# A change to a kernel

A Trainium2 kernel in Tile for eight cores. Each change is traced through the code before it is run; then its result is given, and at the end why.

## The reference

~~~python
import numpy as np
import jax
import jax.numpy as jnp
def _softmax(x, axis=-1):
    return jax.nn.softmax(x, axis=axis)
def _gelu(x):
    return jax.nn.gelu(x, approximate=True)
def _silu(x):
    return jax.nn.silu(x)
def _sigmoid(x):
    return jax.nn.sigmoid(x)
def _layernorm(x, axis=-1, eps=1e-05):
    m = jnp.mean(x, axis=axis, keepdims=True)
    v = jnp.var(x, axis=axis, keepdims=True)
    return (x - m) / jnp.sqrt(v + eps)
def _scatter_add(tgt, idx, src, axis=0):
    return tgt.at[idx].add(src)
def _segment_sum(src, seg, n):
    return jax.ops.segment_sum(src, seg, n)
kernel_name = 'mk_recurrent_d1_jaxref_r2_63b9a3'
def setup_float32(seed: int=0):
    np.random.seed(seed)
    _w = jnp.asarray
    def _L0_attn_setup():
        import jax, jax.numpy as jnp
        import numpy as np
        import math
        B, L, D, N = (8, 2048, 512, 16)
        key = jax.random.key(0)
        k1, k2, k3, k4, k5, k6 = jax.random.split(key, 6)
        return {'x': jax.random.normal(k1, (B, L, D), dtype=jnp.float32), 'delta': jax.random.normal(k2, (D, N, 1), dtype=jnp.float32), 'alpha': jax.random.normal(k3, (D, N, 1), dtype=jnp.float32), 'beta': jax.random.normal(k4, (D, N, 1), dtype=jnp.float32), 'gamma': jax.random.normal(k5, (D, N), dtype=jnp.float32), 'omega': jax.random.normal(k6, (D,), dtype=jnp.float32)}
    _L0_attn_in = _L0_attn_setup()
    def _L0_ffn_setup():
        import jax, jax.numpy as jnp
        import numpy as np
        D_MODEL = 512
        NUM_EXPERTS = 8
        TOP_K = 2
        key = jax.random.key(0)
        ks = jax.random.split(key, 5)
        scale = 1.0 / np.sqrt(D_MODEL)
        x = jax.random.normal(ks[0], (4, 1024, D_MODEL), dtype=jnp.float32)
        We = jax.random.uniform(ks[1], (NUM_EXPERTS, D_MODEL, D_MODEL), jnp.float32, -scale, scale)
        be = jax.random.uniform(ks[2], (NUM_EXPERTS, D_MODEL), jnp.float32, -scale, scale)
        Wg = jax.random.uniform(ks[3], (NUM_EXPERTS, D_MODEL), jnp.float32, -scale, scale)
        bg = jax.random.uniform(ks[4], (NUM_EXPERTS,), jnp.float32, -scale, scale)
        return {'x': x, 'We': We, 'be': be, 'Wg': Wg, 'bg': bg}
    _L0_ffn_in = _L0_ffn_setup()
    _d = {'L0_attn_x': _L0_attn_in['x'], 'L0_attn_delta': _L0_attn_in['delta'], 'L0_attn_alpha': _L0_attn_in['alpha'], 'L0_attn_beta': _L0_attn_in['beta'], 'L0_attn_gamma': _L0_attn_in['gamma'], 'L0_attn_omega': _L0_attn_in['omega'], 'L0_ffn_We': _L0_ffn_in['We'], 'L0_ffn_be': _L0_ffn_in['be'], 'L0_ffn_Wg': _L0_ffn_in['Wg'], 'L0_ffn_bg': _L0_ffn_in['bg']}
    _x0 = _d['L0_attn_x']
    _d['L0_attn_x'] = jax.random.normal(jax.random.fold_in(jax.random.key(0), 1), (2, 4096, 512), dtype=_x0.dtype)
    del _x0
    return _d
def reference_float32(L0_attn_x, L0_attn_delta, L0_attn_alpha, L0_attn_beta, L0_attn_gamma, L0_attn_omega, L0_ffn_We, L0_ffn_be, L0_ffn_Wg, L0_ffn_bg):
    def _L0_attn_ref(x, delta, alpha, beta, gamma, omega):
        import jax, jax.numpy as jnp
        import numpy as np
        import math
        B, L, D, N = (8, 2048, 512, 16)
        b, l, d = x.shape
        n_state = gamma.shape[-1]
        scale = math.sqrt(1.0 / n_state)
        residual = x * omega
        xt = jnp.swapaxes(x, -1, -2)
        p = jax.nn.sigmoid(delta)
        a = jax.nn.sigmoid(alpha)
        q = 1.0 - p * a
        t = jnp.arange(l, dtype=x.dtype)
        vander = t[None, None, :] * jnp.log(q)
        kernel = p * beta * jnp.exp(vander)
        k = jnp.einsum('dnl,dn->dl', kernel, gamma * scale)
        n_fft = 2 * l
        k_f = jnp.fft.rfft(k, n=n_fft)
        x_f = jnp.fft.rfft(xt, n=n_fft)
        out = jnp.fft.irfft(x_f * k_f, n=n_fft)[..., :l]
        return jnp.swapaxes(out, -1, -2) + residual
    def _L0_ffn_ref(x, We, be, Wg, bg):
        import jax, jax.numpy as jnp
        import numpy as np
        D_MODEL = 512
        NUM_EXPERTS = 8
        TOP_K = 2
        B, S, D = x.shape
        xf = x.reshape(-1, D)
        gate_logits = xf @ Wg.T + bg
        topk_vals, topk_idx = jax.lax.top_k(gate_logits, TOP_K)
        gate_w = jax.nn.softmax(topk_vals, axis=-1)
        all_out = jnp.einsum('nd,ehd->neh', xf, We) + be
        sel = jnp.take_along_axis(all_out, topk_idx[:, :, None], axis=1)
        out = jnp.sum(sel * gate_w[:, :, None], axis=1)
        return out.reshape(B, S, D)
    x = L0_attn_x
    xn = _layernorm(x, axis=-1)
    s = _L0_attn_ref(xn, L0_attn_delta, L0_attn_alpha, L0_attn_beta, L0_attn_gamma, L0_attn_omega)
    g = _silu(_L0_ffn_ref(xn, L0_ffn_We, L0_ffn_be, L0_ffn_Wg, L0_ffn_bg))
    x = x + s * g
    return x
_drawn_inputs = setup_float32
def setup_float32(seed=0):
    import zlib
    import numpy as np
    out = dict(_drawn_inputs(seed))
    spreads = {}
    factors = {'L0_ffn_be': 4.592}
    for name, (base, spread) in spreads.items():
        noise = np.random.default_rng([zlib.crc32(name.encode()), seed]).standard_normal(out[name].shape)
        drawn = base * np.exp(spread * noise) if base else spread * noise
        out[name] = jnp.asarray(drawn.astype(out[name].dtype))
    for name, factor in factors.items():
        out[name] = (out[name] * factor).astype(out[name].dtype)
    return out
def setup_inputs():
    return {k: jnp.asarray(v).astype(jnp.bfloat16) for k, v in setup_float32(0).items()}
def reference(**inputs):
    out = reference_float32(**{k: v.astype(jnp.float32) for k, v in inputs.items()})
    return jax.tree.map(lambda v: v.astype(jnp.bfloat16), out)
~~~

## The kernel

This version passes the check below. Lines that stand in the diff are not repeated here, as marked.

~~~python
import contextlib
from concourse import bass, mybir
from concourse.kernels.custom_comms.operand import DstId, remote_transfer
from concourse.libnrt import (
    PhysicalAddress,
    get_dma_mask_from_physical,
    logical_to_physical_core_id,
)
G = [list(range(8))]
BF = mybir.dt.bfloat16
F32 = mybir.dt.float32
ACT = mybir.ActivationFunctionType
OP = mybir.AluOpType
AX = mybir.AxisListType
EIGHT = ("core_a", "core_b", "hbm")
def input_shard_spec():
    return {
        "L0_attn_x": ("core_a", ("core_b", "hbm"), None),
        "L0_attn_delta": (EIGHT, None, None),
        "L0_attn_alpha": (EIGHT, None, None),
        "L0_attn_beta": (EIGHT, None, None),
        "L0_attn_gamma": (EIGHT, None),
        "L0_attn_omega": (EIGHT,),
        "L0_ffn_We": (EIGHT, None, None),
    }
def kernel(tc, ins, outs):
    nc = tc.nc
    x_d = ins["L0_attn_x"]
    we_d = ins["L0_ffn_We"]
    out = outs[0]
    with contextlib.ExitStack() as st:
        st.enter_context(nc.allow_non_contiguous_dma(reason="small parameter loads"))
        pool = st.enter_context(tc.sbuf_pool(name="sbuf", bufs=1))
        ov_ = st.enter_context(tc.sbuf_pool(name="overlay", bufs=1))
        ov2 = st.enter_context(tc.sbuf_pool(name="overlay2", bufs=1))
        rot = st.enter_context(tc.sbuf_pool(name="rot", bufs=3))
        psT = st.enter_context(tc.psum_pool(name="psT", bufs=3))
        psM = st.enter_context(tc.psum_pool(name="psM", bufs=2))
        psC = st.enter_context(tc.psum_pool(name="psC", bufs=2))
        psX = st.enter_context(tc.psum_pool(name="psX", bufs=1))
        dpool = st.enter_context(tc.tile_pool(name="dram", bufs=1, space=bass.MemoryType.DRAM))
        xs = pool.tile([128, 8, 512], BF, name="xs")
        xv = x_d.rearrange("a (t p) d -> p (a t) d", p=128)
        wn = ov_.tile([128, 4, 512], BF, name="wn", offset=61440)
        arf = pool.tile([128, 128], F32, name="arf")
        flip = pool.tile([128, 128], F32, name="flip")
        msk = pool.tile([128, 2, 8], F32, name="msk")
        par = pool.tile([8, 4, 128], BF, name="par")
        wg = pool.tile([8, 512], BF, name="wg")
        idt = pool.tile([128, 128], BF, name="idt")
# ... lines 51 to 57 stand in the diff
            nc.scalar.dma_start(out=wg[:], in_=ins["L0_ffn_Wg"][:, :])
            wv = we_d.rearrange("a (t p) d -> p (a t) d", p=128)
            nc.sync.dma_start(out=wn[:, :, 0:256], in_=wv[:, :, 0:256])
            nc.sync.dma_start(out=wn[:, :, 256:512], in_=wv[:, :, 256:512])
            nc.sync.dma_start(out=bgb[:], in_=bass.AP(tensor=ins["L0_ffn_bg"][:].tensor, offset=0, ap=[[0, 128], [1, 8]]))
            nc.sync.dma_start(out=xs[:, 2:4, :], in_=xv[:, 2:4, :])
            nc.sync.dma_start(out=xs[:, 4:6, :], in_=xv[:, 4:6, :])
            for i, nm in enumerate(["L0_attn_delta", "L0_attn_alpha", "L0_attn_beta"]):
# ... lines 66 to 72 stand in the diff
        eps = pool.tile([128, 1], F32, name="eps")
        xr = ov2.tile([128, 8, 512], BF, name="xr", offset=16384)
# ... lines 75 to 81 stand in the diff
        std = pool.tile([128, 8], F32, name="std")
        rr = pool.tile([128, 2, 8], F32, name="rr")
        xT = ov2.tile([128, 4, 1024], BF, name="xT", offset=0)
        V_ = nc.vector
        def stat(*ts):
            for t in ts:
                V_.bn_stats(out=stats[:, t, :], in_=xs[:, t, :])
            for t in ts:
                V_.bn_aggr(out=mv[:, t, :], in_=stats[:, t, :])
        def rs(g):
            hs = slice(*TR[g])
# ... lines 93 to 100 stand in the diff
            if eng == 0:
                nc.scalar.copy(out=dst, in_=ps[:])
            else:
                V_.tensor_copy(out=dst, in_=ps[:])
        wt = [pool.tile([128, 512 if db < 3 else 520], BF, name="wt%d" % db) for db in range(4)]
        wall = [pool.tile([128, 8, 512 if db < 3 else 520], BF, name="wall%d" % db) for db in range(4)]
        wgT = pool.tile([128, 4, 8], BF, name="wgT")
        sw = pool.tile([128, 8], F32, name="sw")
        bc = lambda a: a.unsqueeze(2).to_broadcast([128, a.shape[1], 8])
# ... lines 110 to 115 stand in the diff
            lo, hi = TR[g]
            pl = psX.tile([128, hi - lo, 8], F32, name="px")
            gt[g]["pl"] = pl
            for t in range(lo, hi):
                for db in range(4):
                    nc.tensor.matmul(pl[:, t - lo, :], lhsT=xT[:, db, t * 128:(t + 1) * 128], rhs=wgT[:, db, :], start=db == 0, stop=db == 3)
        def negmr(g):
            hs = slice(*TR[g])
            V_.scalar_tensor_tensor(out=rr[:, 1, hs], in0=mv[:, hs, 0], scalar=-1.0, in1=rr[:, 0, hs], op0=OP.mult, op1=OP.mult)
        def offsets(g, sums):
            hs, n = slice(*TR[g]), TR[g][1] - TR[g][0]
            off = pool.tile([128, n, 8], F32, name="off%d" % g)
            gt[g]["off"] = off
            V_.tensor_tensor(out=off[:], in0=bc(mv[:, hs, 0]), in1=sums[:].unsqueeze(1).to_broadcast([128, n, 8]), op=OP.mult)
        def gates(g):
            hs, n = slice(*TR[g]), TR[g][1] - TR[g][0]
            lg = pool.tile([128, n, 16], F32, name="lg%d" % g)
# ... lines 133 to 139 stand in the diff
            if n == 2:
                for t in range(n):
                    V_.scalar_tensor_tensor(out=lg[:, t, 0:8], in0=lg[:, t, 0:8], scalar=rr[:, 0, hs.start + t:hs.start + t + 1], in1=bgb[:], op0=OP.mult, op1=OP.add)
            else:
                V_.tensor_tensor(out=l8, in0=l8, in1=bc(rr[:, 0, hs]), op=OP.mult)
                V_.tensor_tensor(out=l8, in0=l8, in1=bgb[:].unsqueeze(1).to_broadcast([128, n, 8]), op=OP.add)
            for t in range(n):
                V_.max(out=lg[:, t, 8:16], in_=lg[:, t, 0:8])
            V_.tensor_tensor(out=ex[:], in0=lg[:], in1=lg[:, :, 8:9].to_broadcast([128, n, 16]), op=OP.subtract)
            nc.scalar.activation(out=ex[:], in_=ex[:], func=ACT.Exp)
            V_.tensor_tensor(out=sel[:], in0=l8, in1=lg[:, :, 9:10].to_broadcast([128, n, 8]), op=OP.is_ge)
        def gates2(g):
            hs = slice(*TR[g])
            ex, sel, den, wr = (gt[g][k] for k in ("ex", "sel", "den", "wr"))
# ... lines 154 to 208 stand in the diff
            for h in range(2):
                V_.tensor_tensor(
                    out=xse[:, 4 * h:4 * h + 4, :, :], in0=xT[:, :, t * 128:(t + 1) * 128].unsqueeze(1).to_broadcast([128, 4, 4, 128]),
                    in1=Wb[:, 4 * h:4 * h + 4, t * 128:(t + 1) * 128].unsqueeze(2).to_broadcast([128, 4, 4, 128]), op=OP.mult)
            return xse
        def scaled_db(xse, t, db, n=1, e0=0, e1=8):
            V_.tensor_tensor(
                out=xse[:, e0:e1, db:db + n, :], in0=xT[:, db:db + n, t * 128:(t + 1) * 128].unsqueeze(1).to_broadcast([128, e1 - e0, n, 128]),
                in1=Wb[:, e0:e1, t * 128:(t + 1) * 128].unsqueeze(2).to_broadcast([128, e1 - e0, n, 128]), op=OP.mult)
        Eb = pool.tile([128, 8, 128], BF, name="Eb")
        U = pool.tile([128, 8, 128], BF, name="U")
        q128 = pool.tile([128, 8], F32, name="q128")
        dec = pool.tile([128, 8, 2, 32], F32, name="dec")
        rf = pool.tile([128, 2, 8], F32, name="rf")
        kd = dpool.tile([8, 2, 256, 4], BF, name="kd")
        Tz = ov_.tile([128, 16, 128, 4], BF, name="Tz", offset=0)
        xn = ov_.tile([128, 8, 8, 64], BF, name="xn", offset=49152)
        xc = ov2.tile([128, 8, 512], BF, name="xc", offset=8192)
        g_ = pool.tile([128, 8, 512], BF, name="g_")
        brow = pool.tile([128, 512], BF, name="brow")
        def part(ps, t, xse, dbs, lo=0, hi=512, start=False, stop=False, es=range(8)):
            for db in dbs:
                for e in es:
                    nc.tensor.matmul(ps[:, lo:hi], lhsT=xse[:, e, db, :], rhs=wall[db][:, e, lo:hi],
                                     start=start and db == dbs[0] and e == 0, stop=stop and db == dbs[-1] and e == 7)
        def bias(ps, t, lo=0, hi=512, start=False, stop=False):
            nc.tensor.matmul(ps[:, lo:hi], lhsT=wTb[:, t * 128:(t + 1) * 128], rhs=brow[:, lo:hi], start=start, stop=stop)
        def silu(ps, t, lo=0, hi=512):
            nc.scalar.activation(out=g_[:, t, lo:hi], in_=ps[:, lo:hi], func=ACT.Silu)
        def experts(t, lo=0, hi=512, xse=None):
            xse = xse or scaled(t)
            ps = psM.tile([128, 512], F32, name="pm")
            bias(ps, t, lo, hi, start=True)
            part(ps, t, xse, (0, 1, 2, 3), lo, hi, stop=True)
            silu(ps, t, lo, hi)
            return xse
        ET = mybir.EngineType
        with tc.manual_schedule(engines={ET.PE, ET.DVE, ET.Activation, ET.Pool, ET.SP}):
            P_ = nc.gpsimd
            P_.iota(idi[:, 0, :], pattern=[[1, 128]], base=0, channel_multiplier=-1)
            P_.iota(idi[:, 1, :], pattern=[[1, 128]], base=-127, channel_multiplier=1)
            P_.iota(idi[:, 2, :], pattern=[[1, 128]], base=0, channel_multiplier=0)
            P_.iota(idi[:, 3, 0:8], pattern=[[-16, 8]], base=0, channel_multiplier=1)
# ... lines 252 to 272 stand in the diff
                    nc.tensor.transpose(ps[:, hb, :], wn[:, hb, db * 128:(db + 1) * 128], idb)
                if eng == 0:
                    nc.scalar.copy(out=wt[db][:, 0:512], in_=ps[:].rearrange("p a b -> p (a b)"))
                else:
                    V_.tensor_copy(out=wt[db][:, 0:512], in_=ps[:].rearrange("p a b -> p (a b)"))
            xtrans(0, 0)
            V_.bn_stats(out=stats[:, 0, :], in_=xs[:, 0, :])
            xtrans(1, 0)
            V_.bn_stats(out=stats[:, 1, :], in_=xs[:, 1, :])
            pg = psX.tile([128, 4, 8], BF, name="px")
            for db in range(4):
                nc.tensor.transpose(pg[:, db, :], wg[:, db * 128:(db + 1) * 128], idb[0:8, 0:8])
            V_.tensor_copy(out=wgT[:], in_=pg[:])
            for t in range(2):
                V_.bn_aggr(out=mv[:, t, :], in_=stats[:, t, :])
            rs(0)
            wtrans(0, 1)
            psw = psC.tile([128, 8], F32, name="pc")
            for db in range(4):
                nc.tensor.matmul(psw[:], lhsT=ones[:], rhs=wgT[:, db, :], start=db == 0, stop=db == 3)
            offsets(0, psw)
            logits(0)
            wtrans(1)
            gates(0)
            V_.tensor_copy(out=sw[:], in_=psw[:])
            nc.scalar.dma_start(out=xs[:, 6:8, :], in_=xv[:, 6:8, :])
            wtrans(2)
# ... lines 300 to 311 stand in the diff
            def spread(i):
                for e in range(4):
                    c = 4 * (i % 2) + e
                    nc.tensor.matmul(sp[i][:, e, :], lhsT=idb[0:8, c:c + 1].to_broadcast([8, 128]), rhs=wrT[:, i // 2 * 128:i // 2 * 128 + 128], start=True, stop=True)
            def spread_out(i):
                nc.scalar.copy(out=Wb[:, 4 * (i % 2):4 * (i % 2) + 4, i // 2 * 128:i // 2 * 128 + 128], in_=sp[i][:])
            def spread_x0(i):
                for h in range(2):
                    e = 4 * i + 2 * h
                    V_.tensor_tensor(out=x0[:, e:e + 2, 0, :], in0=sp[i][:, 2 * h:2 * h + 2, :], in1=xT[:, 0, 0:128].unsqueeze(1).to_broadcast([128, 2, 128]), op=OP.mult)
            spread(0)
            spread_x0(0)
            spread(1)
            spread_x0(1)
            spread(2)
            spread(3)
            spread_out(2)
            spread_out(3)
            spread_out(0)
            spread_out(1)
            pw = psC.tile([128, 4], F32, name="pc")
            def wsums(*hbs):
                for hb in hbs:
                    for db in range(4):
                        nc.tensor.matmul(pw[:, hb:hb + 1], lhsT=wt[db][:, hb * 128:(hb + 1) * 128], rhs=ones[:, 0:1], start=db == 0, stop=db == 3)
            wsums(0, 1)
            coll0 = contextlib.ExitStack()
            cc = coll0.enter_context(tc.collective(replica_groups=G, shared_outs=[w[:] for w in wall], sems=5, stream="b"))
            cuts = [(0, 0, 256), (0, 256, 512), (1, 0, 512), (2, 0, 512), (3, 0, 520)]
            def send(i):
                db, lo, hi = cuts[i]
                return cc.remote_dma_broadcast_einops(wall[db][:, :, lo:hi], wt[db][:, lo:hi], remote_sem=cc.sems[i], repeat="R p f -> S p R f")
            incs = [send(i) for i in range(4)]
            cc.wait_inc(cc.sems[0], incs[0], acquire=[wall[0][:, :, 0:256]])
            part(p0, 0, x0, (0,), 0, 256)
            wsums(2, 3)
            V_.tensor_scalar(out=wt[3][:, 512:516], in0=pw[:], scalar1=-1.0, scalar2=None, op0=OP.mult)
            V_.scalar_tensor_tensor(out=wt[3][:, 516:520], in0=pw[:], scalar=-1.0, in1=wt[3][:, 512:516], op0=OP.mult, op1=OP.subtract)
            scaled_db(x1, 1, 0)
            def gather(t):
                P_.indirect_dma_start(out=xr[:, t, :], out_offset=None, in_=x_d[0], in_offset=bass.IndirectOffsetOnAxis(ap=rix[:, t:t + 1], axis=0))
            for t in range(3):
                gather(t)
            incs.append(send(4))
            for i, (db, lo, hi) in enumerate(cuts[1:]):
                cc.wait_inc(cc.sems[i + 1], incs[i + 1], acquire=[wall[db][:, :, lo:hi]])
            coll0.close()
            pp = psC.tile([128, 4, 8], BF, name="pc")
            for i in range(4):
                nc.tensor.transpose(pp[:, i, :], par[:, i, :], idb[0:8, 0:8])
            nc.scalar.copy(out=pr[:], in_=pp[:])
# ... lines 363 to 369 stand in the diff
            part(p1, 1, x1, (0,), start=True)
            P_.tensor_tensor(out=q[:], in0=ee[:, 0, :], in1=ee[:, 1, :], op=OP.mult)
            P_.tensor_scalar(out=q[:], in0=q[:], scalar1=-1.0, scalar2=1.0, op0=OP.mult, op1=OP.add)
            P_.tensor_tensor(out=cf[:], in0=ee[:, 0, :], in1=pr[:, 2, :], op=OP.mult)
            P_.tensor_tensor(out=cf[:], in0=cf[:], in1=pr[:, 3, :], op=OP.mult)
            P_.tensor_scalar(out=cf[:], in0=cf[:], scalar1=0.25, scalar2=None, op0=OP.mult)
            P_.tensor_tensor(out=cq[:], in0=cf[:], in1=q[:], op=OP.mult)
            for t in range(3, 8):
                gather(t)
            def powers(lo, hi):
# ... lines 380 to 389 stand in the diff
            powers(0, 5)
            for t in range(2, 8):
                V_.bn_stats(out=stats[:, t, :], in_=xs[:, t, :])
            for t in range(2, 8):
                V_.bn_aggr(out=mv[:, t, :], in_=stats[:, t, :])
            xtrans(5, 0)
            xtrans(6, 0)
# ... lines 397 to 406 stand in the diff
            negmr(0)
            negmr(1)
            part(p0, 0, x0, (1,))
            logits(1)
            gates(1)
            scaled_db(x1, 1, 2)
            gates2(1)
            part(p1, 1, x1, (1,), es=range(2))
            prr = psT.tile([128, 2, 8], F32, name="pt")
            nc.tensor.matmul(prr[:].rearrange("p a b -> p (a b)"), lhsT=flip[:], rhs=rr[:].rearrange("p a b -> p (a b)"), start=True, stop=True)
            V_.tensor_copy(out=rf[:], in_=prr[:])
            part(p1, 1, x1, (1,), es=range(2, 8))
            for t in range(8):
                V_.tensor_scalar(out=xn[:, :, t, :], in0=xr[:, t, :].rearrange("p (s c) -> p s c", c=64),
                                 scalar1=rf[:, 0, t:t + 1], scalar2=rf[:, 1, t:t + 1], op0=OP.mult, op1=OP.add)
            with tc.collective(replica_groups=G, shared_outs=[xc[:]], sems=1, stream="a") as cc:
                inc = cc.remote_dma_broadcast_einops(
                    xc[:], xn[:].rearrange("p s t c -> p s (t c)"), remote_sem=cc.sems[0], rearrange="R P S F -> S P R F")
                cc.wait_inc(cc.sems[0], inc, acquire=[xc[:]])
            vzap = Vz[:]
            for h in range(2):
                ps = psT.tile([128, 4, 128], BF, name="pt")
                for b in range(4):
                    nc.tensor.transpose(ps[:, b, :], Eb[:, 4 * h + b, :], idb)
                dst = bass.AP(tensor=vzap.tensor, offset=vzap.offset + 4096 * h, ap=[vzap.ap[0], [1024, 4], [144, 8], [1, 16]])
# ... lines 432 to 437 stand in the diff
            for d8 in range(8):
                nc.sync.dma_start(out=Uz[d8 * 16:(d8 + 1) * 16, :, d8, :], in_=U[d8 * 16:(d8 + 1) * 16, :, :])
            kdap = kd[:]
            nc.sync.dma_start(out=Tz[:], in_=bass.AP(tensor=kdap.tensor, offset=kdap.offset, ap=[[4, 128], [1024, 16], [1, 512]]))
            spread_dma(384, 1024)
            scaled_db(x0, 0, 3)
            biasrows(0)
# ... lines 445 to 462 stand in the diff
            part(p1, 1, x1, (3,), es=range(4))
            bias(p0, 0, stop=True)
            silu(p0, 0)
            part(p1, 1, x1, (3,), es=range(4, 8))
            bias(p1, 1, stop=True)
            silu(p1, 1)
            p2 = psM.tile([128, 512], F32, name="pm")
            bias(p2, 2, start=True)
            part(p2, 2, x2, (0, 1, 2))
            xcv = xc[:].rearrange("p r (t c) -> p (r t) c", c=64)
            pH = psC.tile([128, 8, 64], F32, name="pc")
            for blk in range(8):
                for d8 in range(8):
                    nc.tensor.matmul(pH[:, blk, :], lhsT=Vz[:, blk, d8, :], rhs=xcv[:, :, blk * 8 + d8], start=d8 == 0, stop=d8 == 7)
            S = pool.tile([128, 514], BF, name="S")
            V_.tensor_tensor_scan(out=S[:, 1:513], data0=dec[:].rearrange("p a b c -> p (a b c)"), data1=pH[:].rearrange("p a b -> p (a b)"),
                                  initial=0.0, op0=OP.mult, op1=OP.add)
            V_.memset(S[:, 0:512].rearrange("p (a c) -> p a c", c=32)[:, :, 0:1], 0.0)
            Sv = S[:, 0:512].rearrange("p (b k) -> p b k", k=64)
            part(p2, 2, x2, (3,), stop=True)
            x3 = scaled(3)
            ssend = ov_.tile([128, 64, 64], BF, name="ssend", offset=49152)
            for blk in range(8):
                ps = psC.tile([128, 8, 64], F32, name="pc") if blk % 2 == 0 else psT.tile([128, 8, 64], F32, name="pt")
                for d8 in range(8):
                    nc.tensor.matmul(ps[:, d8, :], lhsT=Tz[:, d8 * 2 + blk // 4, :, blk % 4], rhs=xcv[:, :, blk * 8 + d8], start=True, stop=False)
                    nc.tensor.matmul(ps[:, d8, :], lhsT=Uz[:, blk, d8, :], rhs=Sv[:, blk, :], start=False, stop=True)
                dst = ssend[:, :, blk * 8:(blk + 1) * 8].rearrange("p k c -> p c k")
                if blk in (0, 1, 2, 4, 6):
                    nc.scalar.copy(out=dst, in_=ps[:])
                else:
                    V_.tensor_copy(out=dst, in_=ps[:])
            silu(p2, 2)
        sal = ov2.tile([128, 8, 8, 64], BF, name="sal", offset=16384)
        with tc.collective(replica_groups=G, shared_outs=[sal[:]], sems=1, stream="a") as cc:
            inc = cc.remote_dma_broadcast_einops(
                sal[:].rearrange("p r t c -> p r (t c)"), ssend[:].rearrange("p (r t) c -> p r (t c)", t=8),
                remote_sem=cc.sems[0], rearrange="R P S F -> S P R F")
            cc.wait_inc(cc.sems[0], inc, acquire=[sal[:]])
        big = ov_.tile([128, 8, 8, 512], BF, name="big", offset=0)
        o = ov2.tile([128, 8, 512], BF, name="o", offset=8192)
        ov = out.rearrange("a (r t p) d -> t p (a r) d", p=128, t=8)
        pid = nc.sync.partition_id()
        with tc.collective(replica_groups=G, shared_outs=[big[:]], sems=11, stream="c") as cc:
            passed = cc.remote_sem_update_broadcast(cc.sems[10]).ins
            cc.wait_inc(cc.sems[10], passed.remote_sem_inc(), acquire=[o[:]])
            nsend = [0]
            def combine(t, lo=0, hi=512):
                k = nsend[0]
                nsend[0] += 1
                n = hi - lo
                gv = g_[:, t, lo:hi]
                V_.tensor_tensor(out=gv.rearrange("p (r c) -> p r c", c=64), in0=sal[:, lo // 64:hi // 64, t, :],
                                 in1=gv.rearrange("p (r c) -> p r c", c=64), op=OP.mult)
                V_.tensor_tensor(out=o[:, t, lo:hi], in0=gv, in1=xs[:, t, lo:hi], op=OP.add)
                for arm in tc.SwitchCoreId([mybir.EngineType.Pool], n=256):
                    rank = arm.logical % 8
                    pd = logical_to_physical_core_id(arm.logical - rank, arm.node_id_4 & 1, trn_type="TRN2")
                    pa = PhysicalAddress.from_phys(pd)
                    mask = get_dma_mask_from_physical(arm.pa.phys, pd)
                    cc.remote_dma_fused([remote_transfer(
                        dst_ids=[DstId(rid=pa.rid, pnc=pa.pnc)], dma_engine_mask=mask,
                        remote_sem=cc.sems[k].sem, src=o[:, t, lo:hi], dst=big[:, t, rank, lo:hi])])
                    if rank == 0:
                        cc.wait_inc(cc.sems[k], 96, acquire=[big[:, t, :, lo:hi]])
                with tc.If(pid == 0):
                    nc.sync.dma_start(out=ov[t][:, :, lo:hi], in_=big[:, t, :, lo:hi])
            with tc.manual_schedule(engines={ET.PE, ET.DVE, ET.Activation, ET.Pool}):
                xq = {3: x3, 4: scaled(4)}
                combine(0)
                combine(1)
                combine(2)
                for t in range(3, 6):
                    xq[t + 2] = scaled(t + 2)
                    experts(t, xse=xq[t])
                    combine(t)
                for t in range(6, 8):
                    for lo in (0, 256):
                        experts(t, lo, lo + 256, xse=xq[t])
                        combine(t, lo, lo + 256)
~~~

## The check

Each version is built for the chip and then run in the instruction-level simulator with its race detector on. The run must end, and the outputs must be finite and agree with the reference within bounds. A version can fail by a data race, a semaphore race, a deadlock, NaN or inf, wrong values, a read of memory that it has not written, or a refusal by the build. The simulator fills memory that was never written with NaN and refuses most reads of bytes that still belong to an earlier tile. Tile gives a tile its slot at its first write; tiles of one tag take their slots in the order in which the code first writes them, while other ready work may be reordered; a deadlock over slots is found when the kernel is built. The race detector takes semaphore waits and drains, with what follows from them, as order. Queue order serves between TensorE's matmuls and transposes, except in the row-tile case below; on another engine it does not order a compute instruction's write after an earlier compute instruction's read, whatever the distance. It also counts as data races, when nothing orders them, two engines on one PSUM bank and 32-partition quadrant, reads included; two matmuls from different row tiles of one tiling mode into one bank and quadrant; and two Pool instructions in which different Q7 cores both read or both write the same 16 partitions, the cores being counted from each operand's start partition. A wait on an engine's compute instruction covers its earlier compute instructions. Most reads of SBUF or PSUM bytes last written under another tensor's name are refused, padding included.

## Change 1, to the kernel above

~~~diff
--- before.py
+++ after.py
@@ -51,7 +51,7 @@
         idb = idt[:]
         bgb = pool.tile([128, 8], BF, name="bgb")
         om = pool.tile([8, 8], BF, name="om")
-        beb = pool.tile([8, 512], BF, name="beb")
+        beb = pool.tile([128, 512], BF, name="beb")
         with tc.manual_schedule(engines={mybir.EngineType.SP}):
             nc.scalar.preload_act_table_set("natural_log_exp_and_others")
             nc.sync.dma_start(out=xs[:, 0:2, :], in_=xv[:, 0:2, :])
@@ -66,7 +66,7 @@
                 nc.sync.dma_start(out=par[:, i, :], in_=ins[nm].rearrange("(b q) n o -> b (q n o)", b=8))
             nc.sync.dma_start(out=par[:, 3, :], in_=ins["L0_attn_gamma"].rearrange("(b q) n -> b (q n)", b=8))
             nc.sync.dma_start(out=om[:], in_=ins["L0_attn_omega"].rearrange("(b q) -> q b", b=8))
-            nc.sync.dma_start(out=beb[:], in_=ins["L0_ffn_be"][:, :])
+            nc.sync.dma_start(out=beb[0:8, :], in_=ins["L0_ffn_be"][:, :])
         idi = ov_.tile([128, 4, 128], mybir.dt.int32, name="idi", offset=0)
         rix = pool.tile([128, 8], mybir.dt.int32, name="rix")
         ones = pool.tile([128, 128], BF, name="ones")
@@ -75,7 +75,7 @@
         kr = pool.tile([8, 2, 256, 4], BF, name="kr")
         Vz = ov_.tile([128, 8, 8, 128], BF, name="Vz", offset=32768)
         Uz = ov_.tile([128, 8, 8, 128], BF, name="Uz", offset=16384)
-        wsr = pool.tile([128, 4, 32], BF, name="wsr")
+        wsr = pool.tile([128, 4, 128], BF, name="wsr")
         stats = pool.tile([128, 8, 6], F32, name="stats")
         mv = pool.tile([128, 8, 2], F32, name="mv")
         rstd = pool.tile([128, 8], F32, name="rstd")
@@ -93,8 +93,8 @@
             nc.scalar.activation(out=rstd[:, hs], in_=mv[:, hs, 1], func=ACT.Ln, bias=eps[:])
             nc.scalar.activation(out=rr[:, 0, hs], in_=rstd[:, hs], func=ACT.Exp, scale=-0.5)
             nc.scalar.activation(out=std[:, hs], in_=rstd[:, hs], func=ACT.Exp, scale=0.5)
-        def xtrans(t, eng):
-            ps = psT.tile([128, 4, 128], BF, name="pt")
+        def xtrans(t, eng, pool=psT):
+            ps = pool.tile([128, 4, 128], BF, name="pt" if pool is psT else "pm")
             for db in range(4):
                 nc.tensor.transpose(ps[:, db, :], xs[:, t, db * 128:(db + 1) * 128], idb)
             dst = xT[:, :, t * 128:(t + 1) * 128]
@@ -110,6 +110,8 @@
         wTb = pool.tile([128, 1024], BF, name="wTb")
         wrT = pool.tile([8, 1024], BF, name="wrT")
         Wb = pool.tile([128, 8, 1024], BF, name="Wb")
+        wr1 = ov_.tile([128, 6, 128], BF, name="wr1", offset=4096)
+        l32 = pool.tile([128, 8, 128], BF, name="l32")
         gt = [{} for _ in range(2)]
         TR = [(0, 2), (2, 8)]
         def logits(g):
@@ -133,7 +135,7 @@
             ex = pool.tile([128, n, 16], F32, name="ex%d" % g)
             sel = pool.tile([128, n, 8], F32, name="sel%d" % g)
             den = pool.tile([128, 2, n], F32, name="den%d" % g)
-            wr = pool.tile([128, n, 8], BF, name="wr%d" % g)
+            wr = pool.tile([128, n, 8], BF, name="wr0")[:] if g == 0 else wr1[:, :, 0:8]
             gt[g].update(ex=ex, sel=sel, den=den, wr=wr)
             l8 = lg[:, :, 0:8]
             V_.tensor_tensor(out=l8, in0=gt[g]["pl"][:], in1=gt[g]["off"][:], op=OP.subtract)
@@ -154,55 +156,41 @@
             V_.scalar_tensor_tensor(out=den[:, 1, :], in0=ex[:, :, 9], scalar=1.0, in1=std[:, hs], op0=OP.add, op1=OP.mult)
             V_.tensor_tensor(out=sel[:], in0=ex[:, :, 0:8], in1=sel[:], op=OP.mult)
             V_.reciprocal(out=den[:, 1, :], in_=den[:, 1, :])
-            V_.tensor_tensor(out=wr[:], in0=sel[:], in1=bc(den[:, 1, :]), op=OP.mult)
+            V_.tensor_tensor(out=wr, in0=sel[:], in1=bc(den[:, 1, :]), op=OP.mult)
         def turned(g):
             lo, hi = TR[g]
-            pw = psX.tile([8, hi - lo, 128], BF, name="px")
+            pw = psX.tile([8 if g == 0 else 128, hi - lo, 128], BF, name="px")
             for t in range(hi - lo):
-                nc.tensor.transpose(pw[:, t, :], gt[g]["wr"][:, t, :], idb)
-            V_.tensor_copy(out=wrT[:, lo * 128:hi * 128], in_=pw[:].rearrange("p a b -> p (a b)"))
-        def spread_pe(t, both=False):
-            ts = slice(t * 128, t * 128 + 128)
-            for h in range(2):
-                ps = psT.tile([128, 4, 128], F32, name="pt")
-                for e in range(4):
-                    nc.tensor.matmul(ps[:, e, :], lhsT=idb[0:8, 4 * h + e:4 * h + e + 1].to_broadcast([8, 128]), rhs=wrT[:, ts], start=True, stop=True)
-                if h == 0 or both:
-                    nc.scalar.copy(out=Wb[:, 4 * h:4 * h + 4, ts], in_=ps[:])
-                else:
-                    V_.tensor_copy(out=Wb[:, 4:8, ts], in_=ps[:])
-        def spread_dma(*cuts):
-            wd = dpool.tile([8, 640], BF, name="wd")
-            nc.sync.dma_start(out=wd[:], in_=wrT[:, 384:1024])
+                nc.tensor.transpose(pw[:, t, :], gt[0]["wr"][:, t, :] if g == 0 else wr1[:, t, :], idb)
+            V_.tensor_copy(out=wrT[:, lo * 128:hi * 128], in_=pw[0:8].rearrange("p a b -> p (a b)"))
+        wd = dpool.tile([8, 768], BF, name="wd")
+        def spread_dma(lo, hi):
             wda = wd[:]
-            for lo, hi in zip(cuts[:-1], cuts[1:]):
-                nc.sync.dma_start(out=Wb[:, :, lo:hi], in_=bass.AP(tensor=wda.tensor, offset=wda.offset + lo - 384, ap=[[0, 128], [640, 8], [1, hi - lo]]))
+            nc.sync.dma_start(out=Wb[:, :, lo:hi], in_=bass.AP(tensor=wda.tensor, offset=wda.offset + lo - 256, ap=[[0, 128], [768, 8], [1, hi - lo]]))
         def biasrows(g):
             hs, n = slice(*TR[g]), TR[g][1] - TR[g][0]
             sel, ex, den, wr = (gt[g][k] for k in ("sel", "ex", "den", "wr"))
-            l32 = pool.tile([128, n, 32], BF, name="l32%d" % g)
             lt = gt[g]["off"]
+            l3 = l32[:, hs, :]
             V_.tensor_scalar(out=den[:, 0, :], in0=ex[:, :, 9], scalar1=1.0, scalar2=None, op0=OP.add)
             V_.reciprocal(out=den[:, 0, :], in_=den[:, 0, :])
-            V_.tensor_tensor(out=l32[:, :, 0:8], in0=sel[:], in1=bc(den[:, 0, :]), op=OP.mult)
-            V_.tensor_tensor(out=lt[:], in0=wr[:], in1=bc(mv[:, hs, 0]), op=OP.mult)
-            V_.tensor_copy(out=l32[:, :, 8:24].rearrange("p t (a b) -> p t a b", a=2), in_=lt[:].unsqueeze(2).to_broadcast([128, n, 2, 8]))
-            V_.tensor_tensor(out=l32[:, :, 24:32], in0=lt[:], in1=l32[:, :, 8:16], op=OP.subtract)
-            gt[g]["l32"] = l32
+            V_.tensor_tensor(out=lt[:], in0=wr, in1=bc(mv[:, hs, 0]), op=OP.mult)
+            V_.tensor_tensor(out=l3[:, :, 0:8], in0=sel[:], in1=bc(den[:, 0, :]), op=OP.mult)
+            V_.tensor_copy(out=l3[:, :, 8:24].rearrange("p t (a b) -> p t a b", a=2), in_=lt[:].unsqueeze(2).to_broadcast([128, n, 2, 8]))
+            V_.tensor_tensor(out=l3[:, :, 24:32], in0=lt[:], in1=l3[:, :, 8:16], op=OP.subtract)
         def biasrows2(g):
             lo, hi = TR[g]
-            l32 = gt[g]["l32"]
-            pw = psC.tile([32, hi - lo, 128], BF, name="pc")
+            pw = psC.tile([128, hi - lo, 128], BF, name="pc")
             for t in range(hi - lo):
-                nc.tensor.transpose(pw[:, t, :], l32[:, t, :], idb)
-            V_.tensor_copy(out=wTb[0:32, 128 * lo:128 * hi], in_=pw[:].rearrange("p a b -> p (a b)"))
+                nc.tensor.transpose(pw[:, t, :], l32[:, lo + t, :], idb)
+            V_.tensor_copy(out=wTb[:, 128 * lo:128 * hi], in_=pw[:].rearrange("p a b -> p (a b)"))
         pr = pool.tile([128, 4, 8], F32, name="pr")
         ee = pool.tile([128, 2, 8], F32, name="ee")
         q = pool.tile([128, 8], F32, name="q")
         lq = pool.tile([128, 8], F32, name="lq")
         cf = pool.tile([128, 8], F32, name="cf")
         cq = pool.tile([128, 8], F32, name="cq")
-        mskb = pool.tile([128, 8], BF, name="mskb")
+        mskb = pool.tile([128, 128], BF, name="mskb")
         cE = ov_.tile([128, 8, 128], BF, name="cE", offset=57344)
         def scaled(t):
             xse = rot.tile([128, 8, 4, 128], BF, name="xse")
@@ -252,21 +240,24 @@
             P_.iota(rix[:], pattern=[[128, 8]], base=127, channel_multiplier=-1)
             P_.memset(ones[:], 1.0)
             P_.memset(eps[:], 1e-5)
+            P_.memset(mskb[:].bitcast(F32), 0.0)
             V_.tensor_scalar(out=idt[:], in0=idi[:, 0, :], scalar1=0, scalar2=None, op0=OP.is_equal)
             V_.tensor_scalar(out=flip[:], in0=idi[:, 1, :], scalar1=0, scalar2=None, op0=OP.is_equal)
             V_.tensor_copy(out=arf[:], in_=idi[:, 2, :])
             V_.tensor_scalar(out=msk[:, 0, :], in0=idi[:, 3, 0:8], scalar1=0, scalar2=None, op0=OP.is_ge)
             V_.tensor_scalar(out=msk[:, 1, :], in0=idi[:, 3, 0:8], scalar1=15, scalar2=None, op0=OP.is_le)
-            V_.tensor_tensor(out=mskb[:], in0=msk[:, 0, :], in1=msk[:, 1, :], op=OP.mult)
-            P_.memset(wsr[:], 0.0)
+            V_.tensor_tensor(out=mskb[:, 0:8], in0=msk[:, 0, :], in1=msk[:, 1, :], op=OP.mult)
+            P_.memset(wsr[:].rearrange("p a b -> p (a b)").bitcast(F32), 0.0)
+            P_.memset(beb[:].bitcast(F32), 0.0)
+            P_.memset(wr1[:].rearrange("p a b -> p (a b)").bitcast(F32), 0.0)
+            P_.memset(l32[:].rearrange("p a b -> p (a b)").bitcast(F32), 0.0)
             P_.memset(kr[:].rearrange("p a b c -> p (a b c)").bitcast(F32), 0.0)
             P_.memset(Vz[:].rearrange("p a b c -> p (a b c)").bitcast(F32), 0.0)
-            P_.memset(Uz[:].rearrange("p a b c -> p (a b c)").bitcast(F32), 0.0)
-            def warm(n):
-                ps = psM.tile([128, 512], F32, name="pm")
+            def warm(n, pool=psM):
+                ps = pool.tile([128, 512], F32, name="pm" if pool is psM else "pc")
                 nc.tensor.matmul(ps[:, 0:n], lhsT=ones[:], rhs=xT[:, 0, 0:128].unsqueeze(1).to_broadcast([128, n // 128, 128]), start=True, stop=True)
             def zeroed(ps):
-                nc.tensor.matmul(ps[:], lhsT=wsr[:].rearrange("p a b -> p (a b)"), rhs=ones[:].unsqueeze(1).to_broadcast([128, 4, 128]), start=True, stop=False)
+                nc.tensor.matmul(ps[:], lhsT=wsr[:, 0, :], rhs=ones[:].unsqueeze(1).to_broadcast([128, 4, 128]), start=True, stop=False)
             def wtrans(db, eng=0):
                 ps = psT.tile([128, 4, 128], BF, name="pt")
                 for hb in range(4):
@@ -300,12 +291,12 @@
             warm(256)
             wtrans(3)
             xtrans(2, 0)
-            warm(512)
+            xtrans(3, 0, psM)
             gates2(0)
             turned(0)
             p0 = psM.tile([128, 512], F32, name="pm")
             zeroed(p0)
-            warm(128)
+            warm(128, psC)
             x0 = rot.tile([128, 8, 4, 128], BF, name="xse")
             x1 = rot.tile([128, 8, 4, 128], BF, name="xse")
             sp = [psT.tile([128, 4, 128], F32, name="pt") for _ in range(3)] + [psX.tile([128, 4, 128], F32, name="px")]
@@ -363,7 +354,6 @@
             nc.scalar.activation(out=ee[:], in_=pr[:, 0:2, :], func=ACT.Exp, scale=-1.0)
             nc.scalar.activation(out=ee[:], in_=ee[:], func=ACT.Ln, bias=1.0)
             nc.scalar.activation(out=ee[:], in_=ee[:], func=ACT.Exp, scale=-1.0)
-            xtrans(3, 0)
             part(p0, 0, x0, (0,), 256, 512)
             xtrans(4, 0)
             p1 = psM.tile([128, 512], F32, name="pm")
@@ -380,10 +370,10 @@
                 for b in range(lo, hi):
                     nc.scalar.activation(out=Eb[:, b, :], in_=arf[:], func=ACT.Exp, scale=lq[:, b:b + 1])
             def taps(h):
-                ps = psC.tile([8, 4, 128], F32, name="pc")
+                ps = psC.tile([128, 4, 128], F32, name="pc")
                 nc.tensor.matmul(ps[:].rearrange("p a b -> p (a b)"), lhsT=mskb[:], rhs=cE[:, 4 * h:4 * h + 4, :].rearrange("p a b -> p (a b)"), start=True, stop=True)
-                nc.scalar.copy(out=kr[:, h, 127:255, :].rearrange("p u b -> p b u"), in_=ps[:])
-                V_.tensor_tensor(out=kr[:, h, 127, :], in0=ps[:, :, 0], in1=om[:, 4 * h:4 * h + 4], op=OP.add)
+                nc.scalar.copy(out=kr[:, h, 127:255, :].rearrange("p u b -> p b u"), in_=ps[0:8])
+                V_.tensor_tensor(out=kr[:, h, 127, :], in0=ps[0:8, :, 0], in1=om[:, 4 * h:4 * h + 4], op=OP.add)
             scaled_db(x0, 0, 1)
             scaled_db(x1, 1, 1)
             nc.scalar.activation(out=lq[:], in_=q[:], func=ACT.Ln)
@@ -397,10 +387,9 @@
             xtrans(7, 0)
             powers(5, 8)
             rs(1)
-            P_.memset(brow[:].bitcast(F32), 0.0)
-            P_.memset(wTb[:].bitcast(F32), 0.0)
             P_.tensor_tensor(out=cE[:], in0=Eb[:], in1=cf[:].unsqueeze(2).to_broadcast([128, 8, 128]), op=OP.mult)
             P_.tensor_tensor(out=U[:], in0=Eb[:], in1=cq[:].unsqueeze(2).to_broadcast([128, 8, 128]), op=OP.mult)
+            P_.memset(Uz[:].rearrange("p a b c -> p (a b c)").bitcast(F32), 0.0)
             nc.scalar.activation(out=q128[:], in_=lq[:], func=ACT.Exp, scale=128.0)
             offsets(1, sw)
             scaled_db(x0, 0, 2)
@@ -432,6 +421,8 @@
                 nc.scalar.copy(out=dst, in_=ps[:].rearrange("p b (d n) -> p b d n", n=16))
             part(p0, 0, x0, (2,))
             turned(1)
+            nc.sync.dma_start(out=wd[:], in_=wrT[:, 256:1024])
+            spread_dma(256, 384)
             taps(0)
             taps(1)
             nc.sync.dma_start(out=kd[:], in_=kr[:])
@@ -445,18 +436,17 @@
             biasrows(1)
             scaled_db(x1, 1, 3)
             part(p1, 1, x1, (2,))
-            spread_pe(2)
             V_.tensor_copy(out=wsr[:, :, 8:16], in_=wall[3][:, :, 512:516].rearrange("p e h -> p h e"))
             V_.tensor_copy(out=wsr[:, :, 16:24], in_=wall[3][:, :, 516:520].rearrange("p e h -> p h e"))
             V_.tensor_copy(out=wsr[:, :, 24:32], in_=wsr[:, :, 8:16])
             part(p0, 0, x0, (3,))
             biasrows2(0)
             biasrows2(1)
-            pb = psC.tile([32, 512], F32, name="pc")
-            nc.tensor.matmul(pb[:], lhsT=idb[0:8, 0:32], rhs=beb[:], start=True, stop=False)
+            pb = psT.tile([128, 512], F32, name="pt")
+            nc.tensor.matmul(pb[:], lhsT=idb, rhs=beb[:], start=True, stop=False)
             for hb in range(4):
                 nc.tensor.matmul(pb[:, hb * 128:(hb + 1) * 128], lhsT=wsr[:, hb, :], rhs=idb, start=False, stop=hb == 3)
-            nc.scalar.copy(out=brow[0:32, :], in_=pb[:])
+            nc.scalar.copy(out=brow[:], in_=pb[:])
             x2 = scaled(2)
             V_.tensor_copy(out=dec[:], in_=q128[:].unsqueeze(2).to_broadcast([128, 8, 64]).rearrange("p a (b c) -> p a b c", b=2))
             V_.memset(dec[:, :, :, 0:1], 0.0)
~~~

### Trace

1. Hunks in order.
 - `beb` grows from [8,512] to [128,512], and its load now writes `beb[0:8, :]`.
 - `wsr` grows to [128,4,128].
 - `xtrans` takes a pool argument (tag "pt" or "pm").
 - New `wr1` (overlay, offset 4096) and `l32` [128,8,128].
 - `gates`, `gates2` and `turned`: group 1 uses `wr1`, with a 128-row `pw` in psX.
 - `spread_pe` goes. `wd` becomes [8,768] and `spread_dma` takes one range.
 - `biasrows` and `biasrows2` use 128 columns and rows. `mskb` becomes [128,128].
 - New Pool memsets of `mskb`, `beb`, `wr1`, `l32`. The `Uz` memset moves later. `warm` takes a pool.
 - `xtrans(3, 0, psM)` replaces `warm(512)`, and `warm(128, psC)` is used.
 - `taps` runs at 128 rows. The memsets of `brow` and `wTb` go.
 - `wd` and `spread_dma(256, 384)` come after `turned(1)`. `pb` is [128,512] in psT with K=128, and `brow` is copied whole.

2. SBUF space: does the growth still fit? Bytes per partition, padded to 32.
 - xs 8192; arf, flip, msk, par, wg, idt, bgb, om 3456; beb 1024: 12672.
 - rix, ones, eps 320; kr 4096; wsr 1024; stats, mv, rstd, std, rr 384: 18496.
 - wt 4128; wall 32896; wgT and sw 96: 55616.
 - wTb 2048; wrT 2048; Wb 16384; l32 2048: 78144.
 - off, lg, ex, sel, den, wr0 1664; pr, ee, q, lq, cf, cq 320; mskb 256: 80384.
 - Eb and U 4096; q128, dec, rf 2144; g_ 8192; brow 1024; S 1056: 96896.
 - Overlays 65536 and 24576, rot 24576: 211584.
 The Trainium skill's SBUF page gives about 208 KiB usable. This fits with about 1,200 to spare.

3. `wr1` occupies overlay bytes 4096 to 5632. `idi` ends at 2048, so those two are disjoint. `Tz` covers 0 to 16384. Its DMA is written before `biasrows(1)`, which still reads `wr1` through `V_.tensor_tensor(out=lt[:], in0=wr, in1=bc(mv[:, hs, 0]), op=OP.mult)`. Can that lock? The `Tz` DMA on SP must wait for the release of `wr1`, hence for that DVE read. Behind it on SP stands `spread_dma(384, 1024)`. The DVE work ahead of the read is `scaled_db(x0, 0, 3)` (Wb columns 0 to 127) and `biasrows(0)`. Neither needs `Tz` or columns 384 and up. The wait graph has no cycle as far as exact regions go, so `Tz` is only delayed.

4. PSUM tags. The "pm" sequence is `warm(256)`, `xtrans(3)`, p0, p1. p0 takes the slot of the PE-only warm tile, and p1 needs `xtrans(3)` to be copied out by ACT, which depends on nothing later. The "pc" sequence around the change is psw, warm, pw, pp. psw is read by `V_.tensor_copy(out=sw[:], in_=psw[:])` before pw is needed. `pb` in "pt" follows tiles that have all been evacuated. Every new tile is at most one 2 KiB bank: the six-tile bf16 ones are 1536 bytes and `pb` is 2048. No slot cycle appears.

5. `turned(1)`: transposes of `wr1[:, t, :]` (128 by 128) for t = 0..5 give pw [128,6,128]. `wr1` columns 8 to 127 hold the memset zeros, and columns 0 to 7 come from `gates2(1)`, written later. The copy takes `pw[0:8]` into wrT columns 256 to 1023, and `wd` receives those 768. `spread_dma(256, 384)` reads from offset 0, and `spread_dma(384, 1024)` from offset 128 with row step 768, ending at 768. `scaled(2)` reads Wb 256 to 383 after that DMA, so the loss of `spread_pe(2)` is covered.

6. `biasrows` and `biasrows2`: `l32` is zeroed whole, then columns 0 to 31 are written for tiles 0 to 1 and 2 to 7. The transposes fill wTb columns 0 to 255 and 256 to 1023 over 128 rows, rows 32 to 127 being zero. The removed `wTb` memset is therefore not missed. The reordered `lt` product precedes the copies that use it.

7. `wsr`: zeroed whole, with columns 8 to 31 filled later. `zeroed(p0)` uses `wsr[:, 0, :]` while it is still zero, and the PE read precedes the fill in code. `mskb` is zeroed before `out=mskb[:, 0:8]` is written, so `taps` rows 8 to 127 are zero and unread. The `Uz` memset still precedes the `Uz` DMAs in code.

8. `beb`: who writes it, and in what order? The load `nc.sync.dma_start(out=beb[0:8, :], in_=ins["L0_ffn_be"][:, :])` stands in the first SP block. Much later, inside the second `manual_schedule` block, Pool runs `P_.memset(beb[:].bitcast(F32), 0.0)`. It covers all 128 partitions and all 512 bf16 columns (256 fp32 words), partitions 0 to 7 included. For `mskb`, `wsr`, `l32`, `wr1` and `kr` the memset comes before the data; for `beb` alone the data comes before the memset.
 Tile tracks the write after write in code order, so the memset waits for the DMA and then clears it. That makes it neither a race nor an unwritten read.

9. Is `beb` loaded again? The only other mention is `nc.tensor.matmul(pb[:], lhsT=idb, rhs=beb[:], start=True, stop=False)`. Every omitted stretch stands in the diff, and none holds a second load. So pb starts from zeros. The four `wsr` matmuls add rows 8 to 31 only, since `wsr` columns 0 to 7 are zero. `brow[0:8, :]` is therefore all zero instead of `be`.

10. How far does this reach? `bias` adds wTb^T times `brow`. Rows 0 to 7 of wTb are the gate weights, and their partners are now 0, so the expert bias vanishes for every token. `be` is drawn uniform within 1/sqrt(512) = 0.044 and scaled by 4.592, so within 0.203 (standard deviation about 0.117). An expert output without bias has standard deviation near 0.58. The silu input is off by around a tenth on most elements and the result is multiplied by s, which is a sizeable, finite error.

11. The remaining places, `brow` copied whole from all 128 rows of pb and `warm` with K=128, read only written bytes. Ranking: the erased `beb` is certain on every schedule. The wait of `Tz` on `wr1` (step 3) is the only other risk, and it closes on exact regions. The forecast is a run that builds, ends and gives finite outputs lacking the expert bias: wrong values.

Verdict before the run: it gives wrong values (chance of passing: 3 in 100).

### Result

The version gave wrong values.

~~~text
AssertionError: relative error 5.657274e-02 > 2e-2
assert 0.0565727449651751 < 0.02
~~~

## Trying a fix

Steps 8 and 9 found this fault. The reported relative error, 5.657274e-02 against the bound 2e-2, is the sizeable finite error that step 10 forecast. The repair tried here makes `beb[0:8, :]` receive `be` after its memset; moving the load keeps the Pool order.

~~~diff
--- before.py
+++ after.py
@@ -67,5 +67,4 @@
             nc.sync.dma_start(out=par[:, 3, :], in_=ins["L0_attn_gamma"].rearrange("(b q) n -> b (q n)", b=8))
             nc.sync.dma_start(out=om[:], in_=ins["L0_attn_omega"].rearrange("(b q) -> q b", b=8))
-            nc.sync.dma_start(out=beb[0:8, :], in_=ins["L0_ffn_be"][:, :])
         idi = ov_.tile([128, 4, 128], mybir.dt.int32, name="idi", offset=0)
         rix = pool.tile([128, 8], mybir.dt.int32, name="rix")
@@ -250,4 +249,5 @@
             P_.memset(wsr[:].rearrange("p a b -> p (a b)").bitcast(F32), 0.0)
             P_.memset(beb[:].bitcast(F32), 0.0)
+            nc.sync.dma_start(out=beb[0:8, :], in_=ins["L0_ffn_be"][:, :])
             P_.memset(wr1[:].rearrange("p a b -> p (a b)").bitcast(F32), 0.0)
             P_.memset(l32[:].rearrange("p a b -> p (a b)").bitcast(F32), 0.0)
~~~

Tile makes the DMA wait for the Pool memset and the `pb` matmul wait for the DMA, so rows 0 to 7 hold `be` and rows 8 to 127 hold zeros. SP now waits for a memset that depends on no SP work issued later, so no cycle arises, and no tile grows. A second fault hidden behind the value error is the remaining risk, and it looks small because the first run reached the comparison. Chance of passing: 90 in 100.

The patched version passed the check.

The run confirms that moving the load behind the memset cures the value fault; it was in the simulator, not on a chip. Nothing of the change is given up except the place of the load: it now waits for the Pool memset, where before the memset waited for the load. Putting the memset ahead of the load in the first SP block would be another place, which no run tried.

## Why change 1 failed

The case is decided by the order of the writes: Tile keeps two writes of the same bytes in code order, so the last one decides what the matmul reads. The rule comes from the code and from how Tile orders accesses. A chip would be harmed as well, since the ordered program itself erases the bias. In the kernel before the change, `beb` had eight rows, all filled by the load, and no memset.

The trace in hindsight. The forecast of wrong values was right, and by the real cause. Steps 8 to 10 decided it, and they hold.

Step 2's "about 1,200 to spare" stands when recounted: 96896 + 65536 + 24576 + 24576 = 211584. The build accepted the size.

Step 3's doubt, whether the `Tz` DMA can lock on `wr1`, is settled by the runs, which built and ended; the patched version keeps that overlay and order.

Step 10's size of the error was an estimate.

To carry over. When a tile is enlarged and a memset is added to zero its padding, check that every load or other write whose bytes the memset also covers stands after the memset in the code; Tile keeps the order written, so a later full memset erases the data without any race. A memset of padding columns alone may stand on either side of the load.
